# A change to a kernel

A Trainium2 kernel in raw Bass. Each change is traced through the code before it is run; then its result is given, and at the end why.

## The inputs

From the reference program:

~~~python
kernel_name = 'mk_perceiver_d2_seqx_r8_75a08e'
~~~

The reference program's inputs, by name, type and shape:

~~~text
x: float32 [8, 32, 256]
ctx_2048: float32 [8, 512, 256]
mask_BxS2_bk0: bool [8, 512]
L0_xattn_ln_w: float32 [256]
L0_xattn_ln_b: float32 [256]
L0_xattn_wq: float32 [2048, 256]
L0_xattn_wq_scale: float32 []
L0_xattn_q_in_scale: float32 [256]
L0_xattn_wqx: float32 [2048, 256]
L0_xattn_wqx_scale: float32 []
L0_xattn_qx_in_scale: float32 [256]
L0_xattn_wk: float32 [1024, 256]
L0_xattn_wk_scale: float32 []
L0_xattn_k_in_scale: float32 [256]
L0_xattn_wv: float32 [1024, 256]
L0_xattn_wv_scale: float32 []
L0_xattn_v_in_scale: float32 [256]
L0_xattn_w_kv_x: float32 [2048, 256]
L0_xattn_qln_w: float32 [128]
L0_xattn_qln_b: float32 [128]
L0_xattn_kln_w: float32 [128]
L0_xattn_kln_b: float32 [128]
L0_xattn_qxln_w: float32 [128]
L0_xattn_qxln_b: float32 [128]
L0_xattn_kxln_w: float32 [128]
L0_xattn_kxln_b: float32 [128]
L0_xattn_wproj: float32 [256, 4096]
L0_xattn_proj_w_scale: float32 []
L0_xattn_proj_in_scale: float32 []
L0_xattn_proj_smooth: float32 [4096]
L0_attn_Wxproj: float32 [129, 256]
L0_attn_Winproj: float32 [64, 256]
L0_attn_Woutproj: float32 [256, 64]
L0_attn_conv_w: float32 [256, 1, 4]
L0_attn_conv_b: float32 [256]
L0_attn_A_log: float32 [64]
L0_attn_D: float32 [256]
L0_ffn_Wr: float32 [256, 8]
L0_ffn_Wg: float32 [8, 256, 256]
L0_ffn_Wu: float32 [8, 256, 256]
L0_ffn_Wd: float32 [8, 256, 256]
L1_attn_Wq: float32 [256, 256]
L1_attn_Wk: float32 [256, 64]
L1_attn_Wv: float32 [256, 64]
L1_attn_Wo: float32 [256, 256]
L1_ffn_lut: float32 [16]
L1_ffn_gate_idx: int32 [688, 256]
L1_ffn_up_idx: int32 [688, 256]
L1_ffn_down_idx: int32 [256, 688]
~~~

## The kernel

This version passes the check below. Parts that the changes do not touch are left out, as marked.

~~~python
from contextlib import ExitStack
import concourse.bass as bass
from concourse import mybir
fp32 = mybir.dt.float32
fp32r = mybir.dt.float32r
bf16 = mybir.dt.bfloat16
u16 = mybir.dt.uint16
u8 = mybir.dt.uint8
i32 = mybir.dt.int32
ALU = mybir.AluOpType
ACT = mybir.ActivationFunctionType
AX = mybir.AxisListType.X
DS = bass.DynSlice
B, S, C, NK = 8, 32, 256, 512
# ... lines 15 to 19 left out
VARIANT = [0, 0, 1, 3, 3, 2]
# ... lines 21 to 45 left out
WORDS = [
# ... lines 47 to 63 left out
    ("keysT", CT * B * NK, TAIL, LATE), ("mask", 2 * TT * NK, TAIL, LATE),
# ... lines 65 to 97 left out
def build(nc, io, out):
    ctx = ExitStack()
    with ctx:
# ... lines 101 to 112 left out
        PS = ctx.enter_context(nc.psum_tensor("PS", [128, 4096], fp32))
# ... lines 114 to 128 left out
        def bank(n, *dims):
            v = PS[:, n * 512:(n + 1) * 512]
            if len(dims) == 2:
                return v[:, 0:dims[0] * dims[1]].rearrange("p (a b) -> p a b", a=dims[0])
            if len(dims) == 3:
                return v[:, 0:dims[0] * dims[1] * dims[2]].rearrange("p (a b c) -> p a b c", a=dims[0], b=dims[1])
            return v
# ... lines 136 to 153 left out
        amax, asum = small(32), small(32)
# ... lines 155 to 174 left out
        dve_step, act_step, pool_step = sem("dve_step"), sem("act_step"), sem("pool_step")
# ... lines 176 to 235 left out
        def act_rstd(act, step, n, k, src=None, scale=1.0):
            act.wait_ge(ln_var, k + 1)
            step(nc.scalar.activation(rs0[:, 0:n], mv[:, 0:n, 1] if src is None else src, ACT.Ln, scale=scale, bias=eps))
            nc.scalar.activation(rs0[:, 0:n], rs0[:, 0:n], ACT.Exp, scale=-0.5).then_inc(ln_rstd, 1)
# ... lines 240 to 296 left out
        def keep_clock(n, nb):
            for _ in range(n):
                nc.tensor.matmul(bank(nb), busy[:, 0:128], busy, start=True, stop=True)
        def loop_pe(pe, turn, mix_core, scores_core):
            def step(b, k, pair=None, prev=True, more=True, late_pair=None, scored=False):
                if not scored:
                    scores(b, k)
                if prev:
                    mix(b - 1, 1 - k, 0)
                maxima(b)
                if prev and more:
                    mix(b - 1, 1 - k, 1)
                    total(b - 1)
                    spread(b)
                elif prev:
                    mix(b - 1, 1 - k, 1, range(2))
                    spread(b)
                    mix(b - 1, 1 - k, 1, range(2, KT))
                    total(b - 1)
                else:
                    spread(b)
                if pair is not None:
                    values(pair, 0)
                    values(pair, 1)
                if late_pair is not None:
                    keys(b + 1, 1 - k, range(2))
                    values(late_pair, 0)
                    values(late_pair, 1)
                    keys(b + 1, 1 - k, range(2, KT))
                elif more:
                    keys(b + 1, 1 - k)
# ... lines 328 to 496 left out
        def loop_act(act, self_step, read_queries, core_exponentials, smooth):
# ... lines 498 to 513 left out
            def key_rstd(b, k):
# ... lines 515 to 517 left out
                self_step(nc.scalar.activation(krs0, ssq[:, k], ACT.Ln, scale=1.0 / D, bias=eps))
                nc.scalar.activation(krs0, krs0, ACT.Exp, scale=-0.5).then_inc(krstd_ready, 1)
            def step(b, k, prev=True, more=True, next_context=True):
                if b == 0:
                    squares(1, 1, 0)
                if more:
                    split_A(act, b + 1)
                if b:
                    for m in range(3):
                        leaf(act, b - 1, m)
                if prev and more:
                    inverse(b - 1)
                if next_context:
                    split_context(b + 2, k)
                if more:
                    for t in range(1 if b == 0 else 0, KT):
                        squares(b + 1, 1 - k, t)
                    key_rstd(b + 1, 1 - k)
                exponentials(b, k)
                if prev and not more:
                    inverse(b - 1)
            def exponentials(b, k):
                act.wait_ge(shifted, b + 1)
                nc.scalar.activation(sS[k], sS[k], ACT.Exp, scale=SCALE).then_inc(p_ready, 1)
            def inverse(b):
                act.wait_ge(sum_full, b + 1)
                self_step(nc.scalar.activation(R, bank(2), ACT.Ln))
                nc.scalar.activation(R, R, ACT.Exp, scale=-1.0).then_inc(r_ready, 1)
# ... lines 546 to 573 left out
        def leaf(act, k, m):
# ... lines 575 to 580 left out
            nc.scalar.activation(lutt[:, m, :], low_bit[:, m, :], ACT.Identity, scale=lut_gap[:, k:k + 1],
                                 bias=col("lut", 2 * k)).then_inc(lut_leaf, 1)
# ... lines 583 to 615 left out
        def loop_dve(dve, self_step, quantize_core):
# ... lines 617 to 637 left out
            def step(b, k, pair=None, next_context=True, late_pair=None):
                score_tiles(b, k)
                if b == 1:
                    add_core()
                    low_bits(dve, self_step, 2)
                    even_part(2)
                    lo_of_context(dve, 2, 0)
                    dve.wait_ge(bits_ready, 3)
                if b > 1:
                    lo_of_A(dve, b + 1)
                sums(b - 1, 1 - k)
                maxima(b)
                if b == 1:
                    lo_of_A(dve, 2)
                term(dve, b - 1, 0)
                shift(b, k)
                normalise(b - 1, 1 - k)
                if pair is not None:
                    read_values(pair, 0)
                    quantize_values(pair, 0)
                if next_context:
                    lo_of_context(dve, b + 2, k)
                if b == 4:
                    split_weights()
                term(dve, b - 1, 1)
                if pair is not None:
                    read_values(pair, 1)
                    quantize_values(pair, 1)
                term(dve, b - 1, 2)
                if late_pair is not None:
                    for hf in range(2):
                        read_values(late_pair, hf)
                        quantize_values(late_pair, hf)
                key_scale(b + 1, 1 - k)
# ... lines 672 to 715 left out
            def maxima(b):
                dve.wait_ge(tr_full, b + 1)
                self_step(nc.vector.tensor_reduce(mcol, bank(4, 4, 128), AX, ALU.max))
# ... lines 719 to 815 left out
        diagD, diag_tap = buf("mask", CT, 128), buf("mask", 4, 128, skip=CT * 128)
# ... lines 817 to 828 left out
        mask = buf("mask", TT, NK)
        negm = buf("mask", TT, NK, skip=TT * NK)
        mask_u8 = buf("maskraw", TT, NK, dtype=u8)
        mask_raw = buf("maskraw", TT, NK // 4, dtype=i32)
        pr = buf("probs", TT, NK)
# ... lines 834 to 851 left out
        ld_w = {n: sem("ld_" + n) for n in ("ssm", "keysT", "keys", "mask", "rot")}
# ... lines 853 to 859 left out
        mask_ready, sc_full, sc_shift, sc_exp, pt_full, pt_ready, read_full = (sem(n) for n in (
            "mask_ready", "sc_full", "sc_shift", "sc_exp", "pt_full", "pt_ready", "read_full"))
        qkv_full, rot_ready, v_ready, rsc_full, rsc_shift, rsc_exp, rp_ready, rmix_full, oT_ready, wo_full = (
            sem(n) for n in ("qkv_full", "rot_ready", "v_ready", "rsc_full", "rsc_shift", "rsc_exp", "rp_ready",
                             "rmix_full", "oT_ready", "wo_full"))
# ... lines 865 to 876 left out
        SCORED, PROBED, READ, KEYED, ASKED, VALUED = (6, 7), (0, 1), (2, 3), (6, 1), (7, 2), (0, 3)
# ... lines 878 to 880 left out
        def tail_sync(sp):
# ... lines 882 to 891 left out
            for j in range(TT):
                for b4 in range(4):
                    sp.dma_start(mask_raw[32 * b4:32 * b4 + 32, j, :],
                                 io["mask"][4 * j + b4:4 * j + b4 + 1, :].broadcast_to([32, NK // 4])).then_inc(ld_w["mask"], 16)
            sp.wait_ge(proj_out, 2)
            for b in range(B):
                sp.dma_start(keysT_all[:, :, b, :], io["ctxT"][b]).then_inc(ld_w["keysT"], 16)
            for b in range(4):
                sp.dma_start(keys_all[:, b, :, :], io["ctx"][b]).then_inc(ld_w["keys"], 16)
            for e in range(4, NE):
                sp.wait_ge(gu_full, 2 * (e - 4) + 2)
                sp.dma_start(wgu[e - 4], io["gate_up"][e]).then_inc(ld_e[e - 4], 16)
                sp.dma_start(keys_all[:, e, :, :], io["ctx"][e]).then_inc(ld_w["keys"], 16)
            sp.wait_ge(x_ready, XC["moe"] + 1)
            sp.dma_start(wq_r, io["wq_rot"]).then_inc(ld_w["rot"], 16)
            sp.dma_start(wk_r.rearrange("p (a c) n -> p a c n", a=2), io["wk_rot"]).then_inc(ld_w["rot"], 16)
            sp.dma_start(wv_r, io["wv_rot"]).then_inc(ld_w["rot"], 16)
            sp.dma_start(wo_r, io["wo_rot"]).then_inc(ld_w["rot"], 16)
            for j in range(TT):
                sp.wait_ge(x_ready, XC["ffn"] + j)
                sp.dma_start(out[:, j, :], x[:, j, :]).then_inc(stored, 16)
            sp.wait_ge(stored, 16 * TT)
        def tail_pe(pe):
            def turn_half(k, j):
                pe.wait_ge(ln_done, 2 * k + j)
                for c in range(CT):
                    last = nc.tensor.transpose(bank(TURNED[k, j], CT, 128)[:, c, :], h[:, j, c * 128:c * 128 + 128], ident)
                last.then_inc(turned, 1)
            def half(j):
                return slice(j * 128, j * 128 + 128)
            def project_half(o, i, j):
                for c in range(CT):
                    last = nc.tensor.matmul(o[0:SSM, half(j)], w_ssm[:, c, i * SSM:(i + 1) * SSM],
                                            hpad[:, c, 4 * j:4 * j + 4, 3:S + 3], start=c == 0, stop=c == CT - 1)
                return last
            def convolve_half(j):
                for k in range(4):
                    last = nc.tensor.matmul(bank(4)[:, half(j)], diag_tap[:, k, :], hpad[:, 1, 4 * j:4 * j + 4, k:S + k],
                                            start=k == 0, stop=k == 3)
                return last
            turn_half(1, 0)
            keep_clock(3, 7)
            pe.wait_ge(ld_w["ssm"], 48)
            pe.wait_ge(taps_ready, 1)
            pe.wait_ge(padded, 1)
            project_half(bank(3), 2, 0)
            convolve_half(0)
            turn_half(1, 1)
            project_half(bank(2), 0, 0)
            pe.wait_ge(hT_ready, 1)
            project_half(bank(3), 2, 1).then_inc(ssm_p, 1)
            convolve_half(1).then_inc(conv_full, 1)
            project_half(bank(2), 0, 1).then_inc(ssm_p, 1)
            pe.wait_ge(conv_ready, 1)
            pe.wait_ge(first_ready, 1)
            nc.tensor.matmul(bank(0)[0:SSM, 0:T], w_ssm[:, 0, 3 * SSM:4 * SSM], xc[:, 0, :], start=True, stop=False)
            pe.wait_ge(conv_copied, 1)
            nc.tensor.matmul(bank(0)[0:SSM, 0:T], w_ssm[:, 1, 3 * SSM:4 * SSM], xc[:, 1, :], start=False, stop=True)\
                .then_inc(ssm_x, 1)
            for c in range(CT):
                last = nc.tensor.matmul(bank(7)[0:SSM, 0:T], w_ssm[:, c, SSM:2 * SSM], hpad[:, c, :, 3:S + 3],
                                        start=c == 0, stop=c == CT - 1)
            last.then_inc(ssm_p, 1)
            o = bank(5, TT, C)
            for j in range(TT):
                for c in range(CT):
                    nc.tensor.matmul(o[:, j, c * 128:c * 128 + 128], xc[:, c, j * 128:j * 128 + 128],
                                     diagD[:, c, :], start=j == 0 and c == 0, stop=False, skip_group_check=True)
            pe.wait_ge(hm_ready, 1)
            for j in range(TT):
# ... lines 962 to 970 stand in the diff
                for c in range(CT):
                    last = nc.tensor.matmul(o[:, j, :], hT[:, c, j * 128:j * 128 + 128], wr[:, c, :],
                                            start=c == 0, stop=c == CT - 1)
            last.then_inc(route_full, 1)
            def gate_up(n):
                e, halves = ITEMS[n]
                k, t = n % 2, tokens(halves)
                split = len(halves) == 2
                if split:
                    pe.wait_ge(gu_split, e + 1)
                else:
                    pe.wait_ge(ld_e[e % 4], 32)
                if n > 1:
                    pe.wait_ge(act_ready, 7 if n == 9 else n - 1)
                for i in range(2):
                    o = bank(gate_bank(n) + i, CT, T)
                    for m in range(CT):
                        for c in range(CT):
                            w = slice(c * C + m * 128, c * C + m * 128 + 128)
                            if not split:
                                last = nc.tensor.matmul(o[:, m, t], wgu[e % 4][:, i, w], hT[:, c, t], start=c == 0,
                                                        stop=c == CT - 1)
                                continue
                            nc.tensor.matmul(o[:, m, t], wgu_hi[k][:, i, w], hT_hi[:, c, t], start=c == 0, stop=False)
                            nc.tensor.matmul(o[:, m, t], wgu_hi[k][:, i, w], hT_lo[:, c, t], start=False, stop=False)
                            last = nc.tensor.matmul(o[:, m, t], wgu_lo[e % 4][:, i, w], hT_hi[:, c, t],
                                                    start=False, stop=c == CT - 1)
                    last.then_inc(gu_full, 1)
            def down(n):
                e, halves = ITEMS[n]
                k = n % 2
                pe.wait_ge(act_ready, n + 1)
                if n > 1:
                    pe.wait_ge(moe_added, n)
                o = bank(4 + k, TT, C)
                for j in halves:
                    for m in range(CT):
                        last = nc.tensor.matmul(o[:, j, :], am[k][:, m, j * 128:j * 128 + 128],
                                                wdn[:, e, m * C:(m + 1) * C], start=m == 0, stop=m == CT - 1)
                last.then_inc(down_full, 1)
            pe.wait_ge(hT_split, 2)
            gate_up(0)
            gate_up(1)
            pe.wait_ge(ld_down, 16)
            down(0)
            for n in range(2, 7):
                gate_up(n)
                down(n - 1)
            gate_up(7)
            gate_up(8)
            down(6)
            down(7)
            gate_up(9)
            down(8)
            down(9)
            def read_scores(j):
                pe.wait_ge(hT_ready, 4 + j)
                for c in range(CT):
                    for b in range(4 * j, 4 * j + 4):
                        q0 = 32 * (b % 4)
                        last = nc.tensor.matmul(bank(SCORED[j])[q0:q0 + 32, :], hT[:, c, b * S:b * S + S], keysT_all[:, c, b, :],
                                                start=c == 0, stop=c == CT - 1, skip_group_check=True)
                last.then_inc(sc_full, 1)
            def turn_probs(j):
                pe.wait_ge(sc_exp, j + 1)
                for t in range(KT):
                    last = nc.tensor.transpose(bank(PROBED[j], KT, 128)[:, t, :], pr[:, j, t * 128:t * 128 + 128], ident)
                last.then_inc(pt_full, 1)
            def read_mix(j):
                pe.wait_ge(pt_ready_act, j + 1)
                for t in range(KT):
                    for b in range(4 * j, 4 * j + 4):
                        q0 = 32 * (b % 4)
                        last = nc.tensor.matmul(bank(READ[j])[q0:q0 + 32, 0:C], pT[:, j, t * 128 + q0:t * 128 + q0 + 32],
                                                keys_all[:, b, t, :], start=t == 0, stop=t == KT - 1,
# ... lines 1046 to 1060 stand in the diff
                pe.wait_ge(hT_ready, 6 + j)
                for a in range(2):
                    for c in range(CT):
                        last = nc.tensor.matmul(bank(KEYED[j], 4, 128)[:, a, :], wk_r[:, a * CT + c, :], hT[:, c, t],
                                                start=c == 0, stop=c == CT - 1)
                last.then_inc(qkv_full, 1)
                for a in range(4):
                    for c in range(CT):
                        last = nc.tensor.matmul(bank(ASKED[j], 4, 128)[:, a, :], wq_r[:, c, a * 128:(a + 1) * 128],
                                                hT[:, c, t], start=c == 0, stop=c == CT - 1)
                last.then_inc(qkv_full, 1)
                for c in range(CT):
                    last = nc.tensor.matmul(bank(VALUED[j])[:, 0:256], hT[:, c, t], wv_r[:, c, :],
                                            start=c == 0, stop=c == CT - 1)
                last.then_inc(qkv_full, 1)
            def rotary_scores(j):
                pe.wait_ge(rot_ready, j + 1)
                if j:
                    pe.wait_ge(rsc_shift, 1)
                for g in range(4):
                    for b in range(4 * j, 4 * j + 4):
                        q0 = 32 * (b % 4)
                        last = nc.tensor.matmul(bank(4 + g)[q0:q0 + 32, 0:128],
                                                kr[32 * g:32 * g + 32, b * S:b * S + S],
                                                qr[32 * g:32 * g + 32, :, b * S:b * S + S], start=True, stop=True)
                last.then_inc(rsc_full, 1)
            def rotary_mix(j):
                rpv = rs_.rearrange("p (j g h a) q -> p g j a h q", g=4, j=TT, h=2)
                pe.wait_ge(v_ready, TT)
                pe.wait_ge(rp_ready, j + 1)
                for b4 in range(4):
                    q0 = 32 * b4
                    for g in range(4):
                        for a in range(2):
                            last = nc.tensor.matmul(bank(MIXED[j][b4])[32 * g:32 * g + 32, 0:64],
                                                    vr[q0:q0 + 32, j, 128 * a + 32 * g:128 * a + 32 * g + 32],
                                                    rpv[q0:q0 + 32, g, j, a], start=a == 0, stop=a == 1)
                last.then_inc(rmix_full, 1)
            def rotary_out(j):
                pe.wait_ge(oT_ready_act, j + 1)
                for h2 in range(2):
                    last = nc.tensor.matmul(bank(PROJECTED[j])[:, 0:C], oT[:, h2, j * 128:j * 128 + 128], wo_r[:, h2, :],
                                            start=h2 == 0, stop=h2 == 1)
                last.then_inc(wo_full, 1)
            turn_half(4, 0)
            pe.wait_ge(sc_shift, 2)
            pe.wait_ge(ld_w["rot"], 64)
            rotary_inputs(0)
            turn_half(4, 1)
            rotary_scores(0)
            rotary_inputs(1)
            pe.wait_ge(v_ready, 1)
            keep_clock(3, 0)
# ... lines 1114 to 1121 stand in the diff
                i0, i1 = FFN_PARTS[p]
                o = bank(HIDDEN[j][2 * p + m], 4, 128)
                for i in range(i0, i1):
                    for c in range(CT):
                        w0 = c * IPAD + i * 128
                        last = nc.tensor.matmul(o[:, i - i0, :], lutw[:, m, w0:w0 + 128], hT[:, c, t],
                                                start=c == 0, stop=c == CT - 1)
                last.then_inc(ffn_full, 1)
            def ffn_down(j, p):
                i0, i1 = FFN_PARTS[p]
                pe.wait_ge(ffn_ready, 2 * j + p + 1)
                for i in range(i0, i1):
                    last = nc.tensor.matmul(bank(SUMMED[j])[:, 0:C], hm[:, i, j * 128:j * 128 + 128],
                                            lutw[:, 2, i * C:(i + 1) * C], start=i == 0, stop=i == IT - 1,
                                            skip_group_check=True)
                if p == 1:
                    last.then_inc(ffn_out, 1)
            keep_clock(3, 0)
            rotary_mix(1)
            for m in range(2):
                pe.wait_ge(lut_added[m], 16 * (LUTN // 2 - 1))
            pe.wait_ge(hT_ready, 8)
            ffn_in(0, 0, 0)
            rotary_out(1)
            ffn_in(0, 0, 1)
            ffn_in(0, 1, 0)
            ffn_in(0, 1, 1)
            pe.wait_ge(lut_added[2], 16 * (LUTN // 2 - 1))
            ffn_down(0, 0)
            turn_half(5, 1)
            ffn_down(0, 1)
            pe.wait_ge(hT_ready, 9)
            ffn_in(1, 0, 0)
            ffn_in(1, 0, 1)
            ffn_in(1, 1, 0)
            ffn_in(1, 1, 1)
            ffn_down(1, 0)
            ffn_down(1, 1)
        def tail_act(act, step):
            def first_rstd(j):
                act.wait_ge(ln_var, 7 + j)
                step(nc.scalar.activation(rs0[:, j:j + 1], mv[:, j, 1:2], ACT.Ln, bias=eps))
                nc.scalar.activation(rs0[:, j:j + 1], rs0[:, j:j + 1], ACT.Exp, scale=-0.5).then_inc(ln_rstd, 1)
            act.wait_ge(st_full, 32)
            for c in range(CT):
                nc.scalar.activation(diagD[:, c, :], ident, ACT.Copy, scale=col("ssm_d", c))
            for k in range(4):
                last = nc.scalar.activation(diag_tap[:, k, :], ident, ACT.Copy, scale=col("conv_w", 4 + k))
            last.then_inc(taps_ready, 1)
            first_rstd(0)
            act.wait_ge(loop_over, 3)
            act.wait_ge(hpad_zero, 1)
            act.wait_ge(turned, 1)
            nc.scalar.activation(hpad[:, :, 0:4, 3:S + 3], bank(TURNED[1, 0], CT, 4, S), ACT.Copy).then_inc(padded, 1)
            first_rstd(1)
            step(nc.scalar.activation(negA[0:SSM, :], col("a_log")[0:SSM, :], ACT.Exp))
            step(nc.scalar.activation(negA[0:SSM, :], negA[0:SSM, :], ACT.Copy, scale=-1.0))
            act.wait_ge(ssm_p, 1)
            step(nc.scalar.activation(sy, bank(3)[0:SSM, 0:T], ACT.Abs))
            step(nc.scalar.activation(sy, sy, ACT.Exp, scale=-1.0))
            nc.scalar.activation(sy, sy, ACT.Ln, bias=ones[0:SSM, 0:1]).then_inc(soft_out, 1)
            act.wait_ge(conv_full, 1)
            nc.scalar.activation(xc[:, 1, :], bank(4)[:, 0:T], ACT.Identity, bias=col("conv_b", 1)).then_inc(conv_copied, 1)
            act.wait_ge(soft_in, 1)
            later = [a.rearrange("p (b s) -> p b s", b=B)[:, :, 1:S] for a in (sa, sx)]
            nc.scalar.activation(later[0], later[1], ACT.Exp, scale=negA[0:SSM, :]).then_inc(decay, 1)
            def hi_of_experts(e):
                act.wait_ge(ld_e[e % 4], 16 * (e // 4 + 1))
                if e > 1:
                    act.wait_ge(gu_full, 2 * e - 2)
                nc.scalar.activation(wgu_hi[e % 2], wgu[e % 4], ACT.Copy).then_inc(gu_hi_ready, 1)
            hi_of_experts(0)
            hi_of_experts(1)
            act_rstd(act, step, TT, 8)
            nc.scalar.preload_act_table(ACT.Silu)
            for j in range(TT):
                t = slice(128 * j, 128 * j + 128)
                act.wait_ge(hT_ready, 2 + j)
                nc.scalar.activation(hT_hi[:, :, t], hT[:, :, t], ACT.Copy).then_inc(hT_hi_ready, 1)
            def silu(n):
                k, t = n % 2, tokens(ITEMS[n][1])
                act.wait_ge(gu_full, 2 * n + 1)
                if n > 1:
                    act.wait_ge(act_ready, same_place(n) + 1)
                nc.scalar.activation(sg[k][:, :, t], bank(gate_bank(n), CT, T)[:, :, t], ACT.Silu).then_inc(silu_ready, 1)
            for n in range(len(ITEMS)):
                silu(n)
                if n + 2 < NE - 2:
                    hi_of_experts(n + 2)
                if 1 <= n <= 3:
                    leaf(act, LUTN // 2 - 1, n - 1)
                if n == 1:
                    act.wait_ge(gap_ready, 1)
                    nc.scalar.activation(gate2[:, 0, :], gate2[:, 1, :], ACT.Tanh, scale=0.5).then_inc(gap_tanh, 1)
            nc.scalar.preload_act_table_set("natural_log_exp_and_others")
            def half_rstd(k, j):
                act.wait_ge(ln_var, 2 * k + 4 + j)
                step(nc.scalar.activation(rs0[:, j:j + 1], mv[:, j, 1:2], ACT.Ln, bias=eps))
# ... lines 1220 to 1226 stand in the diff
                nc.scalar.activation(pT[:, j, :], bank(PROBED[j]), ACT.Copy).then_inc(pt_ready_act, 1)
            def copy_values(j):
                act.wait_ge(qkv_full, 3 * j + 3)
                nc.scalar.activation(vr[:, j, :], bank(VALUED[j])[:, 0:256], ACT.Copy).then_inc(v_ready, 1)
            def rotary_exponentials(j):
                act.wait_ge(rsc_shift, j + 1)
                r = rs_[:, 16 * j:16 * j + 16, :]
                nc.scalar.activation(r, r, ACT.Exp, scale=0.25).then_inc(rsc_exp, 1)
            def turn_heads(j):
                act.wait_ge(rmix_full, j + 1)
                for b4 in range(4):
                    last = nc.scalar.copy(oT[:, :, 128 * j + 32 * b4:128 * j + 32 * b4 + 32], bank(MIXED[j][b4], 8, 2, S)[:, 0])
                last.then_inc(oT_ready_act, 1)
            half_rstd(3, 0)
            half_rstd(3, 1)
            read_exponentials(0)
            copy_probs(0)
            read_exponentials(1)
            copy_probs(1)
            half_rstd(4, 0)
            half_rstd(4, 1)
            copy_values(0)
            rotary_exponentials(0)
            copy_values(1)
            turn_heads(0)
            rotary_exponentials(1)
            half_rstd(5, 0)
            turn_heads(1)
            def ffn_silus(j, p):
                t = slice(128 * j, 128 * j + 128)
                i0, i1 = FFN_PARTS[p]
                act.wait_ge(ffn_full, 4 * j + 2 * p + 1)
                nc.scalar.activation(sgf[:, i0:i1, t], bank(HIDDEN[j][2 * p], 4, 128)[:, 0:i1 - i0, :], ACT.Silu)\
                    .then_inc(ffn_silu, 1)
            nc.scalar.preload_act_table(ACT.Silu)
            ffn_silus(0, 0)
            nc.scalar.preload_act_table_set("natural_log_exp_and_others")
            half_rstd(5, 1)
            nc.scalar.preload_act_table(ACT.Silu)
            ffn_silus(0, 1)
            ffn_silus(1, 0)
            ffn_silus(1, 1)
        def tail_pool(pool, step):
            add_terms(pool, LUT_STEPS)
            pool.wait_ge(ld_w["mask"], 16 * B)
# ... lines 1272 to 1278 stand in the diff
                dve.wait_ge(x_ready, XC["ssm"])
                stats(dve, step, TT, [x[:, j, :] for j in range(TT)], 8)
                for j in range(TT):
                    nc.vector.tensor_scalar(h[:, j, :], x[:, j, :], mv[:, j, 0:1], rs[:, j:j + 1],
                                            ALU.subtract, ALU.mult).then_inc(ln_done, 1)
            def first_stats(j):
                step(nc.vector.bn_stats(st[:, j, :], x[:, j, :]))
                nc.vector.bn_aggr(mv[:, j, :], st[:, j, :]).then_inc(ln_var, 1)
                dve.wait_ge(ln_var, 7 + j)
                step(nc.vector.tensor_scalar(var[:, j:j + 1], mv[:, j, 1:2], EPS, None, ALU.add))
            def first_normal(j):
                dve.wait_ge(ln_rstd, 7 + j)
                newton(dve, step, rs[:, j:j + 1], rs0[:, j:j + 1], var[:, j:j + 1], nt[:, j:j + 1])
                nc.vector.tensor_scalar(h[:, j, :], x[:, j, :], mv[:, j, 0:1], rs[:, j:j + 1], ALU.subtract, ALU.mult)\
                    .then_inc(ln_done, 1)
            def pad_second_half():
                dve.wait_ge(turned, 2)
                nc.vector.tensor_copy(hpad[:, :, 4:8, 3:S + 3], bank(TURNED[1, 1], CT, 4, S)).then_inc(hT_ready, 1)
            def read_turned(j):
                dve.wait_ge(turned, 3 + j)
                nc.vector.tensor_copy(hT[:, :, j * 128:j * 128 + 128], bank(TURNED[2, j], CT, 128)).then_inc(hT_ready, 1)
            nc.vector.memset(hpad[:, :, :, 0:3], 0.0).then_inc(hpad_zero, 1)
            dve.wait_ge(first_ready, 1)
            first_stats(0)
            first_normal(0)
            dve.wait_ge(proj_out, 2)
            nc.vector.scalar_tensor_tensor(x[:, 1, :], bank(1)[:, 0:C], pscale, x[:, 1, :], ALU.mult, ALU.add)\
                .then_inc(x_ready, 1)
            dve.wait_ge(x_ready, XC["proj"])
            first_stats(1)
            dve.wait_ge(loop_over, 3)
            dve.wait_ge(hpad_zero, 1)
            first_normal(1)
            step(nc.vector.memset(sa.rearrange("p (b s) -> p b s", b=B)[:, :, 0:1], 0.0))
            pad_second_half()
            dve.wait_ge(padded, 1)
            dve.wait_ge(hT_ready, 1)
            xcv = xc[:, 0, :].rearrange("p (b s) -> p b s", b=B)
            dt = bank(3)[0:SSM, 0:T]
            step(nc.vector.tensor_scalar(xcv, hpad[:, 0, :, 0:S], col("conv_w", 0), col("conv_b", 0), ALU.mult, ALU.add))
            for k in range(1, 4):
                last = nc.vector.scalar_tensor_tensor(xcv, hpad[:, 0, :, k:S + k], col("conv_w", k), xcv, ALU.mult, ALU.add)
                if k < 3:
                    step(last)
            last.then_inc(conv_ready, 1)
            dve.wait_ge(soft_out, 1)
            nc.vector.scalar_tensor_tensor(sx, dt, 0.0, sy, ALU.max, ALU.add).then_inc(soft_in, 1)
            dve.wait_ge(soft_in, 1)
            dve.wait_ge(ssm_p, 2)
            step(nc.vector.tensor_tensor(su, sx, bank(2)[0:SSM, 0:T], ALU.mult))
            dve.wait_ge(ssm_x, 1)
            step(nc.vector.tensor_tensor(su, su, bank(0)[0:SSM, 0:T], ALU.mult))
            dve.wait_ge(decay, 1)
            step(nc.vector.tensor_tensor_scan(sy, sa, su, 0.0, ALU.mult, ALU.add))
            dve.wait_ge(ssm_p, 3)
            nc.vector.tensor_tensor(sz, sy, bank(7)[0:SSM, 0:T], ALU.mult).then_inc(hm_ready, 1)
            def lo_of_experts(e):
                dve.wait_ge(gu_hi_ready, e + 1)
                nc.vector.tensor_tensor(wgu_lo[e % 4], wgu[e % 4], wgu_hi[e % 2], ALU.subtract).then_inc(gu_split, 1)
            lo_of_experts(0)
            dve.wait_ge(ssm_out_full, 1)
            nc.vector.tensor_tensor(x, x, bank(5, TT, C), ALU.add).then_inc(x_ready, 1)
            norm()
            read_turned(0)
            read_turned(1)
            for j in range(TT):
# ... lines 1345 to 1355 left out
            def route_best(k):
                step(nc.vector.tensor_reduce(top[:, k, :], logit, AX, ALU.max))
                step(nc.vector.tensor_tensor(eq, logit, over(top[:, k, :]), ALU.is_equal))
                step(nc.vector.scalar_tensor_tensor(cand, eq, -float(NE), iota8, ALU.mult, ALU.add))
                step(nc.vector.tensor_reduce(best[:, k, :], cand, AX, ALU.min))
                step(nc.vector.tensor_tensor(oh[k], cand, over(best[:, k, :]), ALU.is_equal))
                if k == 0:
                    step(nc.vector.scalar_tensor_tensor(logit, oh[k], -3.0e38, logit, ALU.mult, ALU.add))
# ... lines 1364 to 1371 left out
                nc.vector.tensor_tensor(mixw, mixw, mixt, ALU.add).then_inc(moe_added, 1)
            def activate(n):
                k, t = n % 2, tokens(ITEMS[n][1])
                dve.wait_ge(silu_ready, n + 1)
                dve.wait_ge(gu_full, 2 * n + 2)
                if n > 1:
                    dve.wait_ge(down_full, same_place(n) + 1)
                nc.vector.scalar_tensor_tensor(am[k][:, :, t], sg[k][:, :, t], 7.0, bank(gate_bank(n) + 1, CT, T)[:, :, t],
                                               ALU.min, ALU.mult).then_inc(act_ready, 1)
            def add_expert(n):
                e, halves = ITEMS[n]
                k = n % 2
                dve.wait_ge(down_full, n + 1)
                dve.wait_ge(moe_added, n + 1)
                o = bank(4 + k, TT, C)
                for j in halves:
                    last = nc.vector.scalar_tensor_tensor(x[:, j, :], o[:, j, :], mixw[:, j, e:e + 1], x[:, j, :],
                                                          ALU.mult, ALU.add)
                last.then_inc(moe_added, 1)
            def half_stats(k, j):
                dve.wait_ge(x_ready, 2 * k - 3 + j)
                step(nc.vector.bn_stats(st[:, j, :], x[:, j, :]))
                nc.vector.bn_aggr(mv[:, j, :], st[:, j, :]).then_inc(ln_var, 1)
                dve.wait_ge(ln_var, 2 * k + 4 + j)
                step(nc.vector.tensor_scalar(var[:, j:j + 1], mv[:, j, 1:2], EPS, None, ALU.add))
            def half_normal(k, j):
                dve.wait_ge(ln_rstd, 2 * k + 4 + j)
                newton(dve, step, rs[:, j:j + 1], rs0[:, j:j + 1], var[:, j:j + 1], nt[:, j:j + 1])
                nc.vector.tensor_scalar(h[:, j, :], x[:, j, :], mv[:, j, 0:1], rs[:, j:j + 1], ALU.subtract, ALU.mult)\
                    .then_inc(ln_done, 1)
            def read_half(k, j):
                dve.wait_ge(turned, 2 * k - 1 + j)
                nc.vector.tensor_copy(hT[:, :, 128 * j:128 * j + 128], bank(TURNED[k, j], CT, 128)).then_inc(hT_ready, 1)
            route_logits()
            route_best(0)
            activate(0)
            lo_of_experts(2)
            activate(1)
            route_best(1)
            lo_of_experts(3)
            route_weights()
            add_expert(0)
            for n in range(2, 7):
                activate(n)
                if n + 2 < NE - 2:
                    lo_of_experts(n + 2)
                add_expert(n - 1)
                if n < 5:
                    term(dve, LUT_STEPS + 1, n - 2)
                if n == 4:
                    dve.wait_ge(mask_ready, 1)
                    step(nc.vector.tensor_reduce(attends, mask, AX, ALU.max))
            activate(7)
            activate(8)
            add_expert(6)
            add_expert(7)
            dve.wait_ge(moe_added, 9)
            nc.vector.memset(nt[:, 29:30], 0.0).then_inc(x_ready, 1)
            half_stats(3, 0)
            activate(9)
            add_expert(8)
            half_normal(3, 0)
            add_expert(9)
            dve.wait_ge(moe_added, 11)
            nc.vector.memset(nt[:, 29:30], 0.0).then_inc(x_ready, 1)
            read_half(3, 0)
            half_stats(3, 1)
# ... lines 1439 to 1447 stand in the diff
                step(nc.vector.tensor_tensor(asum[:, j:j + 1], asum[:, j:j + 1], attends[:, j:j + 1], ALU.mult))
            def add_read(j):
                dve.wait_ge(read_full, j + 1)
                nc.vector.scalar_tensor_tensor(x[:, j, :], bank(READ[j])[:, 0:C], asum[:, j:j + 1], x[:, j, :],
# ... lines 1452 to 1460 stand in the diff
            read_weights(1)
            half_normal(4, 0)
            read_half(4, 0)
            add_read(1)
            half_stats(4, 1)
            half_normal(4, 1)
            def rotate_keys(j):
                t = slice(128 * j, 128 * j + 128)
                dve.wait_ge(qkv_full, 3 * j + 1)
                both = kr_kt2[:, :, t].rearrange("p a (b s) -> p a b s", b=4)
                turns = consts[:, CONST["cos"].start:CONST["sin"].stop].rearrange("p (a s) -> p a s", a=2)
                step(nc.vector.tensor_tensor(both, bank(KEYED[j], 4, 4, S)[:, 0:2],
                                             turns.unsqueeze(2).broadcast_to([128, 2, 4, S]), ALU.mult))
                nc.vector.tensor_tensor(kr[:, t], kr[:, t], kt2[:, t], ALU.add)
            def rotate_queries(j):
                t = slice(128 * j, 128 * j + 128)
                mixed = const("mixed").unsqueeze(1).unsqueeze(1).broadcast_to([128, 4, 4, S])
                dve.wait_ge(qkv_full, 3 * j + 2)
                nc.vector.tensor_tensor(qr[:, :, t].rearrange("p a (b s) -> p a b s", b=4), bank(ASKED[j], 4, 4, S),
                                        mixed, ALU.mult).then_inc(rot_ready, 1)
            def rotary_shift(j):
                m = slice(16 * j, 16 * j + 16)
                dve.wait_ge(rsc_full, j + 1)
                src = PS[:, 2048:4096].rearrange("p (g q) -> p g q", g=4)[:, :, 0:128]
                step(nc.vector.transpose(rs_[:, m, :].rearrange("p (g a) q -> p g (a q)", g=4), src))
                step(nc.vector.tensor_reduce(amax[:, m], rs_[:, m, :], AX, ALU.max))
                nc.vector.tensor_tensor(rs_[:, m, :], rs_[:, m, :], amax[:, m].unsqueeze(2).broadcast_to([128, 16, 32]),
                                        ALU.subtract).then_inc(rsc_shift, 1)
            def rotary_sums(j):
                m = slice(16 * j, 16 * j + 16)
                dve.wait_ge(rsc_exp, j + 1)
                step(nc.vector.tensor_reduce(asum[:, m], rs_[:, m, :], AX, ALU.add))
                step(nc.vector.reciprocal(asum[:, m], asum[:, m]))
            def rotary_weights(j):
                m = slice(16 * j, 16 * j + 16)
                step(nc.vector.tensor_tensor(rp_[:, m, :], rs_[:, m, :], asum[:, m].unsqueeze(2)
                                             .broadcast_to([128, 16, 32]), ALU.mult))
                nc.vector.transpose(rs_[:, m, :], rp_[:, m, :]).then_inc(rp_ready, 1)
            def add_rotary(j):
                dve.wait_ge(wo_full, j + 1)
                nc.vector.tensor_tensor(x[:, j, :], x[:, j, :], bank(PROJECTED[j])[:, 0:C], ALU.add).then_inc(x_ready, 1)
            def ffn_products(j, p):
                t = slice(128 * j, 128 * j + 128)
                i0, i1 = FFN_PARTS[p]
                dve.wait_ge(ffn_silu, 2 * j + p + 1)
                dve.wait_ge(ffn_full, 4 * j + 2 * p + 2)
                nc.vector.tensor_tensor(hm[:, i0:i1, t], sgf[:, i0:i1, t],
                                        bank(HIDDEN[j][2 * p + 1], 4, 128)[:, 0:i1 - i0, :], ALU.mult)\
                    .then_inc(ffn_ready, 1)
            rotate_keys(0)
            rotate_queries(0)
            read_half(4, 1)
            rotary_shift(0)
            rotate_keys(1)
            rotary_sums(0)
            rotate_queries(1)
            rotary_weights(0)
            rotary_shift(1)
            add_rotary(0)
            half_stats(5, 0)
            rotary_sums(1)
            half_normal(5, 0)
            rotary_weights(1)
            read_half(5, 0)
            add_rotary(1)
            half_stats(5, 1)
            ffn_products(0, 0)
# ... lines 1528 to 1576 left out
        def _(pe):
# ... lines 1578 to 1593 left out
            keep_clock(3, 0)
# ... lines 1595 to 1691 left out
        def _(act):
# ... lines 1693 to 1700 left out
            def read_chunk(n, quarters=range(4)):
                for q in quarters:
# ... lines 1703 to 1709 left out
                    nc.scalar.activation(dst[:, j, hf * 512:hf * 512 + 512], bank(q), ACT.Copy,
                                         scale=col("w_scale", VARIANT[n])).then_inc(proj_read, 1)
# ... lines 1712 to 1721 left out
            def head_rstd(n):
                act_rstd(act, step, NH, ZORDER.index(n) + 1, src=nt[:, 0:NH], scale=1.0 / D)
            def scale_heads(n):
                k = ZORDER.index(n)
                act.wait_ge(deviations, k + 1)
                for i in SCALED_BY_ACT[n]:
                    hd = raw[RAW_SLOT[n]][:, 1, i * D:(i + 1) * D]
                    last = nc.scalar.activation(hd, hd, ACT.Identity, scale=rs[:, 8 + i:9 + i], bias=nbias[:, 8 + i:9 + i])
                last.then_inc(z_act, 1)
            def read_turn(n, dst, w, b):
                for i in range(4):
                    act.wait_ge(ring_full, RING_AT[f"turn{n}"] + i + 1)
                    src = bank(4 + (RING_AT[f"turn{n}"] + i) % 4, 2, T)
                    nc.scalar.activation(dst[:, 2 * i:2 * i + 2, :], src, ACT.Identity, scale=col(w), bias=col(b))\
                        .then_inc(ring_read["act"], 1)
            act.wait_ge(ln_var, 1)
            step(nc.scalar.activation(rs0[:, 0:TT], mv[:, 0:TT, 1], ACT.Ln, scale=1.0 + EPS, bias=eps_twice))
            nc.scalar.activation(rs0[:, 0:TT], rs0[:, 0:TT], ACT.Exp, scale=-0.5).then_inc(ln_rstd, 1)
# ... lines 1740 to 1742 left out
            for i in range(4):
                read_ring("center", i, wkc[:, 2 * i:2 * i + 2, :], scale=col("kxln_w"))
# ... lines 1745 to 1778 left out
            def core_exponentials(n):
                act.wait_ge(shifted_core, n + 1)
                nc.scalar.activation(at_p[n], at_s[n], ACT.Exp, scale=SCALE).then_inc(exp_core, 1)
            def smooth(n):
                act.wait_ge(ring_full, RING_AT[f"mix{n + 3}"] + 4)
                for i in range(8):
                    src = PS[:, 2048:4096].rearrange("p (b g j h q) -> p g h b j q", b=4, g=4, j=TT, h=HPG)[:, i // 2, i % 2]
                    hd = 8 * n + i
                    last = nc.scalar.activation(y_all[n][:, i, :].rearrange("p (j b q) -> p b j q", j=TT, b=4), src,
                                                ACT.Copy, scale=inv_smooth[:, hd:hd + 1])
# ... lines 1789 to 1803 left out
        def _(dve):
# ... lines 1805 to 1847 left out
            key_means = amax[:, 0:CT * G]
            def key_weight_means():
                dve.wait_ge(ld_wkT, 16)
                step(nc.vector.tensor_reduce(key_means, key_heads, AX, ALU.add))
# ... lines 1852 to 1938 left out
            def core_scores(low):
# ... lines 1940 to 1948 left out
                step(nc.vector.tensor_reduce(amax[:, 0:16], at_s[low], AX, ALU.max))
                nc.vector.tensor_tensor(at_s[low], at_s[low], amax[:, 0:16].unsqueeze(2).broadcast_to([128, 16, 32]),
                                        ALU.subtract).then_inc(shifted_core, 1)
            def core_weights(low):
                dve.wait_ge(exp_core, low + 1)
                step(nc.vector.tensor_reduce(asum[:, 0:16], at_p[low], AX, ALU.add))
# ... lines 1955 to 1974 left out
def kernel(**inputs):
# ... lines 1976 to 1984 left out
    X, M = "L0_xattn_", "L0_attn_"
# ... lines 1986 to 2026 left out
    mask = a["mask_BxS2_bk0"].view(np.int32)
    arrays = {
# ... lines 2029 to 2037 left out
        "mask": mask,
# ... lines 2039 to 2052 left out
~~~

## The check

Each version is built for the chip and then run in the instruction-level simulator with its race detector on. The run must end, and the outputs must be finite and agree with the reference within bounds. A version can fail by a data race, a semaphore race, a deadlock, NaN or inf, wrong values, a read of memory that it has not written, or a refusal by the build. The simulator fills memory that was never written with NaN and refuses most reads of bytes that still belong to an earlier tile.

## Change 1, to the kernel above

~~~diff
--- before.py
+++ after.py
@@ -962,9 +962,10 @@
                 last = nc.tensor.matmul(o[:, j, :], sz[:, j * 128:j * 128 + 128], w_ssmo, start=False, stop=True,
                                         skip_group_check=True)
             last.then_inc(ssm_out_full, 1)
-            keep_clock(11, 6)
+            keep_clock(15, 6)
             turn_half(2, 0)
             turn_half(2, 1)
+            keep_clock(2, 2)
             pe.wait_ge(hT_ready, 3)
             o = bank(7, TT, NE)
             for j in range(TT):
@@ -1046,15 +1047,19 @@
                                                 skip_group_check=True)
                 last.then_inc(read_full, 1)
             turn_half(3, 0)
+            keep_clock(2, 0)
             pe.wait_ge(ld_w["keysT"], 16 * B)
             read_scores(0)
             turn_half(3, 1)
+            keep_clock(2, 0)
             read_scores(1)
             turn_probs(0)
             pe.wait_ge(ld_w["keys"], 16 * B)
             pe.wait_ge(moe_added, 11)
+            keep_clock(3, 4)
             read_mix(0)
             turn_probs(1)
+            keep_clock(3, 4)
             read_mix(1)
             def rotary_inputs(j):
                 t = slice(128 * j, 128 * j + 128)
@@ -1114,8 +1119,9 @@
             rotary_scores(1)
             keep_clock(3, 0)
             rotary_mix(0)
+            keep_clock(2, 4)
             rotary_out(0)
-            keep_clock(8, 2)
+            keep_clock(13, 4)
             turn_half(5, 0)
             def ffn_in(j, p, m):
                 t = slice(128 * j, 128 * j + 128)
@@ -1220,7 +1226,7 @@
                 nc.scalar.activation(rs0[:, j:j + 1], rs0[:, j:j + 1], ACT.Exp, scale=-0.5).then_inc(ln_rstd, 1)
             def read_exponentials(j):
                 act.wait_ge(sc_shift, j + 1)
-                nc.scalar.activation(pr[:, j, :], pr[:, j, :], ACT.Exp, bias=amax[:, j:j + 1],
+                nc.scalar.activation(pr[:, j, :], pr[:, j, :], ACT.Exp, scale=-1.0, bias=amax[:, j:j + 1],
                                      accum_out=asum[:, j:j + 1]).then_inc(sc_exp, 1)
             def copy_probs(j):
                 act.wait_ge(pt_full, j + 1)
@@ -1272,7 +1278,7 @@
             pool.wait_ge(proj_out, 2)
             pool.wait_ge(gu_full, 7)
             step(nc.gpsimd.tensor_copy(mask, mask_u8))
-            nc.gpsimd.tensor_scalar(negm, mask, -1.0, 1e30, ALU.add, ALU.mult).then_inc(mask_ready, 1)
+            nc.gpsimd.tensor_scalar(negm, mask, -1.0, 1e30 * C ** 0.5, ALU.add, ALU.mult).then_inc(mask_ready, 1)
             add_terms(pool, LUT_STEPS + 1)
         def tail_dve(dve, step):
             def norm():
@@ -1439,9 +1445,8 @@
             half_normal(3, 1)
             def masked_scores(j):
                 dve.wait_ge(sc_full, j + 1)
-                step(nc.vector.scalar_tensor_tensor(pr[:, j, :], bank(SCORED[j]), C ** -0.5, negm[:, j, :], ALU.mult, ALU.add))
-            def read_maxima(j):
-                nc.vector.tensor_reduce(amax[:, j:j + 1], pr[:, j, :], AX, ALU.max, negate=True).then_inc(sc_shift, 1)
+                nc.vector.tensor_tensor_reduce(pr[:, j, :], bank(SCORED[j]), negm[:, j, :], -(C ** -0.5), 3.0e38, ALU.add,
+                                               ALU.min, amax[:, j:j + 1]).then_inc(sc_shift, 1)
             def read_weights(j):
                 dve.wait_ge(sc_exp, j + 1)
                 step(nc.vector.reciprocal(asum[:, j:j + 1], asum[:, j:j + 1]))
@@ -1452,9 +1457,7 @@
                                                ALU.mult, ALU.add).then_inc(x_ready, 1)
             masked_scores(0)
             read_half(3, 1)
-            read_maxima(0)
             masked_scores(1)
-            read_maxima(1)
             read_weights(0)
             add_read(0)
             half_stats(4, 0)
~~~

### Trace

1. The diff, hunk by hunk:
 - PE: `keep_clock(11, 6)` becomes `keep_clock(15, 6)`, and `keep_clock(2, 2)` is added after `turn_half(2, 1)`. Banks 6 and 2.
 - PE: `keep_clock(2, 0)` is added after each of `turn_half(3, 0)` and `turn_half(3, 1)`, and `keep_clock(3, 4)` before `read_mix(0)` and `read_mix(1)`. Banks 0 and 4.
 - PE: `keep_clock(2, 4)` is added between `rotary_mix(0)` and `rotary_out(0)`, and `keep_clock(8, 2)` becomes `keep_clock(13, 4)`. Bank 4.
 - ACT: `read_exponentials` gains `scale=-1.0`. Buffers `pr`, `amax`, `asum`.
 - Pool: the `negm` factor is multiplied by `C ** 0.5`.
 - DVE: `masked_scores` becomes one `tensor_tensor_reduce` that writes `pr` and `amax` and increments `sc_shift`; `read_maxima` and its two calls go.

2. What a clock-keeping matmul does. `nc.tensor.matmul(bank(nb), busy[:, 0:128], busy, start=True, stop=True)` has no wait and no increment. Its output is `bank(nb)`, which with no dims is `PS[:, n*512:(n+1)*512]`. Each call therefore overwrites bank `nb`, and must be ordered against any reader of it by the waits already on the PE queue.

3. `keep_clock(15, 6)` and `keep_clock(2, 2)`. The first uses the same bank at the same place as before, four more times. For bank 2, the earlier reader is DVE's `su = sx * bank(2)`. That op precedes `hm_ready`, with stepped ops in between, and PE ran `pe.wait_ge(hm_ready, 1)` before the output matmuls, so that reader is finished. Whether `TURNED[2, j]` is bank 2 stands in left-out lines; nothing rests on it.

4. `keep_clock(2, 0)` around `read_scores`. `turn_half(3, 0)` waits `ln_done` 6, which `half_normal(3, 0)` raises after `activate(9)` on DVE. `activate(9)` itself waited `silu_ready` 10, so gate reads by both engines are over before bank 0 is touched. `turn_probs(0)` writes bank 0 later on the same queue, and the Trainium skill's PSUM page states that matmuls start and complete in program order. `TURNED[3, j]` is not printed.

5. `keep_clock(3, 4)` before the two mixes. Bank 4 was read by `add_expert` for even n, the last being n = 8. `pe.wait_ge(moe_added, 11)` stands directly before the first added call, and 1 + 10 = 11 increments cover all experts. The first rotary write to bank 4 comes later on PE. These calls close on that wait.

6. The softmax rewrite: do the numbers hold? With `scale = -(C ** -0.5) = -1/16`, `pr` becomes -(score + negm)/16, and the min from 3.0e38 gives `amax` = -max of the scaled masked score. ACT then forms `exp(-1.0 * pr + amax)`, which is scaled score minus its maximum, as before. `negm` for a masked place is -1e30 * 16, and divided by 16 it gives -1e30. All magnitudes are below the fp32 limit.

7. Operands of the new instruction: one PSUM tensor (`bank(SCORED[j])`), one SBUF tensor (`negm`), outputs in SBUF. That keeps to the one-PSUM-input rule for VectorE. The removed `step` ordered the score write before `read_maxima` on DVE; the separate read no longer exists. `sc_shift` still gets one increment per j, so ACT's `sc_shift` j + 1 and PE's `sc_shift` 2 can still be met.

8. Moved order: `sc_shift` 1 now rises before `read_half(3, 1)`. Can `turn_probs(0)` run before that read? PE issues `read_scores(1)` first, which waits `hT_ready` 5, the increment of `read_half(3, 1)`. So it cannot.

9. The rotary region, run by hand on PE: `rotary_scores(0)`, `rotary_inputs(1)`, wait `v_ready` 1, `keep_clock(3, 0)`, then `rotary_scores(1)`. The last waits `rot_ready` 2 and `rsc_shift` 1, writes `bank(4 + g)[q0:q0 + 32, 0:128]` for g = 0..3, so banks 4, 5, 6, 7, and raises `rsc_full` to 2. After that come `keep_clock(3, 0)`, `rotary_mix(0)`, and the new `keep_clock(2, 4)`.

10. Who reads the j = 1 scores? DVE's `rotary_shift(1)`: `dve.wait_ge(rsc_full, j + 1)` with value 2, then a transpose from `PS[:, 2048:4096]` viewed as four banks, columns 0:128. Element 2048 is the start of bank 4, so the g = 0 group is columns 0..127 of bank 4.

11. Does any wait place that read before `keep_clock(2, 4)`? Between `rotary_scores(1)` and the new matmuls, PE waits only `v_ready` 2 and `rp_ready` 1 in `rotary_mix(0)`. `v_ready` comes from ACT's `copy_values`, which depends on `qkv_full`. `rp_ready` 1 comes from the last op of `rotary_weights(0)`, and the printed DVE order is `rotary_weights(0)` then `rotary_shift(1)`. So PE is released by the instruction just in front of the read. Completion of the read shows only through its later `rsc_shift` 2, and PE has no wait for 2.

12. `keep_clock(13, 4)`, same question. `rotary_out(0)` adds a wait on `oT_ready_act` 1, from ACT's `turn_heads(0)`. On ACT that stands before `rotary_exponentials(1)`, the one that waits `rsc_shift` 2. So these 13 matmuls are not ordered after the read either. The old call used bank 2, outside banks 4..7.

13. Consequence: a TensorE write to all of bank 4 and a VectorE read of columns 0..127 of the same bank have no ordering edge. If the write lands first, group g = 0 of the second half loses its scores; if both run together, it is a bank collision, which the Trainium skill's PSUM page says raises an error and is not arbitrated. The overlap is structural, whatever the timing.

14. Weighing: the softmax rewrite is algebraically equal and its semaphores balance. The added calls on banks 0, 2 and 6 close on printed waits as far as the lines show. The bank 4 calls in the rotary part are unordered with `rotary_shift(1)` on every schedule, so the race detector should report a PSUM race there first; the wrong values that may come with it rank second. The forecast is a data race on bank 4.

Verdict before the run: it fails with a data race (chance of passing: 4 in 100).

### Result

The version failed with a data race.

~~~text
PsumBankConflict: PSUM bank conflict (core 0): PE WRITE(PS) and the earlier DVE READ(PS) both use PSUM bank 4, partitions 0-31, and nothing orders them: the earlier instruction is DVE instruction #711 and engine PE is only synchronized with DVE instructions through #710.
Prior Instruction I-4628 : DVE StreamTranspose wait:S[rsc_full]>=2 out=[dt.float32@probs_dt.float32_set+512:[[2048, 128], [1, 512]]] in=[dt.float32@PS_set+2048:[[4096, 128], [512, 4], [1, 128]]]  update:S[dve_step]++1
Current Instruction I-2095 :  PE Matmult out=[dt.float32@PS_set+2048:[[4096, 128], [1, 512]]] in=[dt.bfloat16@consts_dt.float32_set:[[992, 128], [1, 512]], dt.bfloat16@consts_dt.float32_set:[[992, 128], [1, 128]]] start_tensor_calc=True stop_tensor_calc=True tile_size=(128, 128) tile_position=(0, 0) 
~~~

## Trying a fix

Steps 9 to 13 found it: DVE #711 is `rotary_shift(1)`'s transpose of bank 4; PE, released by #710, `rotary_weights(0)`'s last op, writes unordered. PE needs `rsc_shift` 2 before `keep_clock(2, 4)`; one wait there also covers `keep_clock(13, 4)`.

~~~diff
--- before.py
+++ after.py
@@ -1120,4 +1120,5 @@
             keep_clock(3, 0)
             rotary_mix(0)
+            pe.wait_ge(rsc_shift, 2)
             keep_clock(2, 4)
             rotary_out(0)
~~~

The last op of `rotary_shift(1)` raises `rsc_shift` to 2 after the stepped transpose, so both bank 4 groups follow the read. The waits on DVE up to it, among them its own `rsc_full` 2 and the `rsc_exp` 1 of `rotary_sums(0)`, need nothing that PE issues after the wait, so no deadlock should arise. `PROJECTED[0]` is not printed; bank 4 there would lose `add_rotary(0)`'s input, which is unlikely since the old `rotary_out(0)` was not ordered after that read either. Chance of passing: 90 in 100.

The patched version passed the check.

The run confirms that the added wait orders both bank 4 groups after the transpose; the patched version was not run on a chip. It cures the fault and keeps every line of the change. It gives up the overlap of `rotary_out(0)` with `rotary_shift(1)`. `PROJECTED[0]` stands in a left-out line. The forecast's argument rests on the first kernel's pass: there `rotary_out(0)` was not ordered after the transpose of banks 4 to 7, so with bank 4 it would have met the same conflict. The clock calls and the softmax rewrite had no run of their own.

## Why change 1 failed

An increment releases a writer only from reads that stand at or before the instruction that raises it. Before the change PE wrote nothing between `rotary_mix(0)` and `rotary_out(0)`, and the eight later fillers used bank 2, outside the scores. On a chip the PSUM page's rule applies: such a write at the same time as the VectorE read raises `PSUM_COLLISION`, and a write that lands first replaces the scores.

The trace in hindsight. The forecast before the first run was right, and by the real cause. Step 11 decided it: PE is released one DVE instruction too early. Step 10's element 2048 as the start of bank 4 recounts as 4 * 512, and step 12's thirteen matmuls were a second instance of the same fault, which the patched version's one wait also covers.

Step 3 is wrong where it says of `TURNED[2, j]` that "nothing rests on it". If `TURNED[2, 0]` or `TURNED[2, 1]` were bank 2, `keep_clock(2, 2)` directly after `turn_half(2, 1)` could overwrite what `read_turned` has yet to read, with no wait between. Step 4 left the like question of `TURNED[3, j]` open because it is not printed. The patched version keeps these calls and passes. Step 11's "only through its later `rsc_shift` 2" is too strong: the message shows the transpose also raising `dve_step`. Its conclusion stands, since the message has PE synchronized with DVE only through #710.

It also keeps the softmax rewrite, so the check accepts the algebra of step 6 and the operands of step 7, and the bank 4 calls before the two read mixes, closed in step 5.

To carry over. When filler matmuls are added or moved to another PSUM bank, find the last access to that bank, read or write, on every other engine and check that a wait already met on PE counts an increment raised by that access or by something ordered after it; an increment from the instruction just before the access does not order it.
